# A change to a kernel

A Trainium2 kernel in raw Bass. Each change is traced through the code before it is run; then its result is given, and at the end why.

## The inputs

From the reference program:

~~~python
kernel_name = 'mk_conv_preact_d4_conv_nhwc256_a6b0e0'
~~~

The reference program's inputs, by name, type and shape:

~~~text
x: float32 [1, 64, 64, 256]
L0_conv_W1: float32 [256, 256, 1, 1]
L0_conv_W3: float32 [256, 256, 3, 3]
L0_conv_W5: float32 [256, 256, 5, 5]
L0_conv_Wdw: float32 [768, 1, 3, 3]
L0_conv_Wproj: float32 [256, 256, 1, 1]
L0_conv_temperature: float32 [8, 1, 1]
L1_conv_w1: float32 [3, 3, 256, 256]
L1_conv_b1: float32 [256]
L1_conv_w2: float32 [3, 3, 256, 256]
L1_conv_b2: float32 [256]
L2_conv_offset_w: float32 [3, 3, 256, 27]
L2_conv_offset_b: float32 [1, 1, 1, 27]
L2_conv_dcn_weight: float32 [256, 256, 3, 3]
L3_conv_mask_h: float32 [8, 64, 64]
L3_conv_mask_w: float32 [8, 64, 64]
L3_conv_Wq: float32 [256, 256]
L3_conv_bq: float32 [256]
L3_conv_Wk: float32 [256, 256]
L3_conv_bk: float32 [256]
L3_conv_Wv: float32 [256, 256]
L3_conv_bv: float32 [256]
L3_conv_Wlepe: float32 [5, 5, 1, 256]
L3_conv_blepe: float32 [256]
L3_conv_Wo: float32 [256, 256]
L3_conv_bo: float32 [256]
~~~

## The kernel

This version passes the check below. Parts that the changes do not touch are left out, as marked.

~~~python
import numpy as np
import concourse.bass as bass
from concourse import mybir
from contextlib import ExitStack
F32, F32R, F16 = mybir.dt.float32, mybir.dt.float32r, mybir.dt.float16
I32 = mybir.dt.int32
ALU = mybir.AluOpType
ACT = mybir.ActivationFunctionType
AX = mybir.AxisListType
ds = bass.ds
P = 128
SIDE = 64
PX = SIDE * SIDE
C = 256
CB = C // P
GROUP = 8
CH = 512
ROWS = CH // SIDE
NCH = PX // CH
HEADS, HD = 8, 32
HPB = P // HD
PAD5 = SIDE + 4
PAD3 = SIDE + 2
class Names:
# ... lines 25 to 28 left out
    def ps(self, name, shape, dt=F32):
        return self.stack.enter_context(self.nc.psum_tensor(f"{self.stage}_{name}", shape, dt))
# ... lines 31 to 38 left out
        self.stats = n.sb("gn_stats", [P, CB, NCH, 6])
# ... lines 40 to 44 left out
        self.scale = n.sb("gn_scale", [P, CB])
        self.shift = n.sb("gn_shift", [P, CB])
        self.step = n.sem("gn_step")
# ... lines 48 to 101 left out
VW = HD
# ... lines 103 to 110 left out
WINO_SLOTS = 4
# ... lines 112 to 127 left out
    for u, (blk, pair) in enumerate(units):
# ... lines 129 to 142 left out
        if step in ("sums", "turn"):
# ... lines 144 to 188 left out
        start, _, engine, step = min((max(clock[engine], ready(step, *q[0])), place, engine, step)
                                     for engine, steps in queues.items()
                                     for place, (step, q) in enumerate(steps.items()) if q)
        at = queues[engine][step].pop(0)
# ... lines 193 to 195 left out
def conv_qkv(nc, x_dram, gm_dram, wq_dram, wk_dram, wv_dram, wdw_dram, heads_dram, pick_dram, ident_dram, q_dram,
             parts_dram, vt_dram):
    with ExitStack() as stack:
# ... lines 199 to 214 left out
        vt = stage[:, :].rearrange("p (h m c) -> p h m c", h=HPB, c=VW)
        gm = n.sb("group_mean", [P, P])
        ident = n.sb("ident", [P, P])
# ... lines 218 to 271 left out
        with nc.Block() as block:
# ... lines 273 to 311 left out
            def _(pe):
                pe.wait_ge(consts, 16 * CONSTS)
                gn.tensor_join(pe, pb[:, 0, 0:CB * 2], gm[:, :])
                def piece(i, part):
                    u, h = divmod(i, 2)
                    blk, pair = units[u]
                    side = taps_x(blk)
                    ib, e = divmod(part, 2)
                    slot = (2 * u + ib) % WINO_SLOTS
# ... lines 321 to 368 left out
                def turn(j, at):
                    if j == 0:
                        pe.wait_ge(united, len(normed_halves))
                    if at != ON_TENSOR:
                        pe.wait_ge(deep, at + 1)
                    for c in range(TC):
                        if at == ON_TENSOR:
                            pe.wait_ge(m_copied, copies_of_conv + c + 1)
                        if j:
                            pe.wait_ge(v_kept, TC * (j - 1) + c + 1)
                        for t in range(TC):
                            mm = pe.transpose(pb[:, c, t * P:(t + 1) * P],
                                              work[:, at % 2, c * CH + t * P:c * CH + (t + 1) * P], ident[:, :])
                        mm.then_inc(v_turned, 1)
# ... lines 383 to 405 left out
            def _(act):
# ... lines 407 to 446 left out
                def keep_v(j, at):
# ... lines 448 to 453 left out
                    for c in range(TC):
# ... lines 455 to 457 left out
                        act.activation(vt[:, :, c * TC:(c + 1) * TC, :].rearrange("p h m c -> p m h c"),
                                       pb[:, c, :].rearrange("p (m h c) -> p m h c", h=HPB, c=HD), ACT.Identity).then_inc(v_kept, 1)
                        act.wait_ge(v_kept, k + 1)
                        act.dma_start(out[blk[1], :, :, m * (TC * VW):(m + 1) * (TC * VW)].rearrange("h p (m c) -> p h m c", c=VW),
                                      vt[:, :, c * TC:(c + 1) * TC, :]).then_inc(v_stored, 16)
                for step, *at in order:
# ... lines 464 to 466 left out
                    elif step == "out" and units[at[0] // 2][1]:
# ... lines 468 to 471 left out
                        act.activation(minus[:, i % 2, :], pm[:, i % 2, 1, :], ACT.Identity).then_inc(m_copied, 1)
# ... lines 473 to 481 left out
                    elif step == "diagonal":
# ... lines 483 to 485 left out
                        act.activation(work[:, ON_TENSOR % 2, c * CH:(c + 1) * CH], pm[:, c // 2, c % 2, :],
                                       ACT.Identity).then_inc(m_copied, 1)
# ... lines 488 to 491 left out
            def _(dve):
                count = 0
# ... lines 494 to 512 left out
                def weights(u, ib):
                    blk, pair = units[u]
# ... lines 515 to 519 left out
                    slot = (2 * u + ib) % WINO_SLOTS
                    up_, down, a = ring[:, slot, 0, 0:w], ring[:, slot, 1, 0:w], even[:, 0:w]
                    dve.wait_ge(raw_loaded, 32 * (i + 1))
                    first = up(combine(a, even[:, w:2 * w], p * p, a))
                    slot_free(dve, u)
                    if taps_x(blk) == 5:
                        odd_sum = up(combine(down, odd[:, w:2 * w], p * p, odd[:, 0:w]))
                        dve.wait_ge(own, first)
# ... lines 528 to 581 left out
                def out(i):
                    nonlocal copies, plus_read
                    u, h = divmod(i, 2)
                    blk, pair = units[u]
# ... lines 586 to 601 left out
                    if pair == 1:
                        dve.tensor_tensor(y[0], top, m, ALU.add).then_inc(m_read, 1)
# ... lines 604 to 627 left out
                def tap(at, k):
# ... lines 629 to 637 left out
                    if t == 4:
                        if kind == 0:
                            dve.wait_ge(q_loaded, 16 * (ob + 1))
                        else:
                            dve.wait_ge(own, count)
# ... lines 643 to 663 left out
                def unit_half(j, at):
                    dve.wait_ge(deep, at + 1)
                    dve.wait_ge(spread, j + 1)
                    dve.scalar_tensor_tensor(out=work[:, at % 2, :], in0=work[:, at % 2, :], scalar=UNIT_SCALE,
                                             in1=pb[:, :, :].rearrange("p c n -> p (c n)"), op0=ALU.mult,
                                             op1=ALU.mult).then_inc(united, 1)
# ... lines 670 to 703 left out
NNB = 3
# ... lines 705 to 707 left out
MT = PX // P
def attention(nc, parts_dram, vt_dram, temp_dram, o_dram, sum_dram, ahead):
    with ExitStack() as stack:
# ... lines 711 to 715 left out
        TS = 4
# ... lines 717 to 725 left out
        scale, shift = affine[:, :, 0], affine[:, :, 1]
# ... lines 727 to 738 left out
        added = n.sem("exps_added")
# ... lines 740 to 749 left out
        with nc.Block() as block:
            @block.sync
            def _(sp):
                sp.dma_start(temp[:, :], temp_dram).then_inc(temp_loaded, 16)
                def load(head, s):
                    at = head * HD
                    for i, (a, b) in enumerate(((0, 0), (0, 1), (1, 0), (1, 1))):
                        part = slice(i * HD, (i + 1) * HD)
                        sp.dma_start(qs[part, s, :], parts_dram[0, a, ds(at, HD), :]).then_inc(loaded[s], 16)
                        sp.dma_start(ks[part, s, :], parts_dram[1, b, ds(at, HD), :]).then_inc(loaded[s], 16)
                    sp.dma_start(vs[s][:, :, :].rearrange("p m c -> p (m c)"),
                                 vt_dram[ds(head, 1), :, :].rearrange("h p n -> (h p) n")).then_inc(v_loaded[s], 16)
                def store(head, nb, slot):
                    sp.wait_ge(pv_free, head * NNB + (nb + 3))
                    for c in range(PARTS):
                        sp.dma_start(o_dram[nb * PARTS + c, ds(head, 1), :, :].rearrange("h c n -> (h c) n"),
                                     out[c * HD:(c + 1) * HD, slot, :]).then_inc(stored[slot], 16)
                    sp.dma_start(sum_dram[ds(head, 1), nb, :, :].rearrange("h c n -> (h c) n"),
                                 out[PARTS * HD:PARTS * HD + PARTS, slot, :]).then_inc(stored[slot], 16)
# ... lines 769 to 787 left out
            def _(pe):
# ... lines 789 to 798 left out
                def total(g, slot, i, c):
                    if c == 0:
                        pe.wait_ge(added, g * (FOURS * ADDS) + (1 + (i + 1) * ADDS))
                    pe.matmul(pv[PARTS * HD:P, slot, 0:QC], pick[:, c, :], four[:, i % TS, c, :],
                              start=i == 0 and c == 0, stop=i == FOURS - 1 and c == PARTS - 1).then_inc(totaled, 1)
                def tiles(g, s, nb, s_next, nb_next, next_loaded=None):
                    slot = (s * NNB + nb) % 2
# ... lines 806 to 826 left out
                pe.wait_ge(added, 1)
# ... lines 828 to 846 left out
            def _(act):
                rate = act.alloc_register("exp_scale")
                def exp(g, slot, mt):
                    act.activation(e[:, mt % R, :, :], sc[:, mt % 2, :, 0:QC], ACT.Exp, scale=rate,
                                   bias=cur[:, slot, 1:2]).then_inc(exped, 1)
                def body(g, slot):
                    act.reg_load(rate, scale[0:1, ds(g, 1)].bitcast(I32))
                    act.wait_ge(cur_ready, g + 1)
                    for mt in range(MT):
                        act.wait_ge(scored, g * MT + (mt + 1))
                        if not isinstance(g, int) or g * MT + mt >= R:
                            act.wait_ge(summed, g * MT + (mt + 1 - R))
                            act.wait_ge(added, g * (FOURS * ADDS) + (adds_until(mt) - R // FOUR * ADDS))
                        exp(g, slot, mt)
# ... lines 861 to 866 left out
                for mt in range(LAG - 2):
                    act.wait_ge(scored, NG * MT + mt + 1)
                    act.wait_ge(summed, NG * MT + mt + 1 - R)
                    act.wait_ge(added, NG * FOURS * ADDS + adds_until(mt) - R // FOUR * ADDS)
                    exp(NG, 0, mt)
            @block.vector
            def _(dve):
                dve.wait_ge(temp_loaded, 16)
                dve.tensor_scalar(scale, temp[:, :], 1.0 / (UNIT_SCALE * UNIT_SCALE), None, ALU.mult).then_inc(tstep, 1)
                dve.tensor_scalar(shift, temp[:, :], -1.0, None, ALU.mult).then_inc(tstep, 1)
# ... lines 877 to 879 left out
                dve.tensor_scalar(temp[:, :], shift, -1.0, SCORE_RANGE, ALU.mult, ALU.add).then_inc(tstep, 1)
# ... lines 881 to 886 left out
                dve.memset(four[:, TS - 1, :, :], 0.0).then_inc(added, 1)
                for i in range(2):
                    dve.memset(spare[:, i:i + 1], 0.0).then_inc(pv_free, 1)
                def put(g, slot):
                    dve.tensor_copy(cur[:, slot, :], affine[:, ds(g, 1), :].rearrange("p g a -> p (g a)")).then_inc(cur_ready, 1)
                def add(g, i):
                    t = four[:, i % TS, :, :]
                    at = (i * FOUR) % R
                    done = g * (FOURS * ADDS) + (1 + i * ADDS)
                    dve.wait_ge(exped, g * MT + (i * FOUR + 2))
                    if not isinstance(g, int) or g or i >= TS:
                        dve.wait_ge(totaled, g * (FOURS * PARTS) + (i - TS + 1) * PARTS + PARTS)
                    dve.tensor_tensor(t, e[:, at, :, :], e[:, at + 1, :, :], ALU.add).then_inc(added, 1)
                    for k in (2, 3):
                        dve.wait_ge(exped, g * MT + (i * FOUR + k + 1))
                        dve.wait_ge(added, done + (k - 1))
                        dve.tensor_tensor(t, t, e[:, at + k, :, :], ALU.add).then_inc(added, 1)
                def move(g, slot):
                    dve.wait_ge(totaled, g * (FOURS * PARTS) + (FOURS * PARTS + PARTS))
                    if not isinstance(g, int) or g >= 2:
                        dve.wait_ge(stored[slot], (g - slot) * (8 * STORES))
                    rows = slice(0, PARTS * HD + PARTS)
                    dve.tensor_copy(out[rows, slot, :], pv[rows, slot, 0:QC]).then_inc(pv_free, 1)
                def group(g, slot):
                    for i in range(FOURS):
                        add(g, i)
                        if i == 1:
                            move(g - 1, 1 - slot)
                            put(g + 1, 1 - slot)
# ... lines 916 to 933 left out
def project(nc, o_dram, sum_dram, w_dram, spread_dram, X, gn):
    with ExitStack() as stack:
# ... lines 936 to 945 left out
        ps = n.ps("ps", [P, 2, CB, CH])
# ... lines 947 to 952 left out
        step = n.sem("step")
        projected = n.sem("projected")
        added = n.sem("added")
# ... lines 956 to 965 left out
        with nc.Block() as block:
# ... lines 967 to 977 left out
            def _(dve):
                def add(c):
                    dve.wait_ge(projected, c + 1)
                    for ob in range(CB):
                        xs = X[:, ob, c * CH:(c + 1) * CH]
                        dve.tensor_tensor(xs, ps[:, c % 2, ob, :], xs, ALU.add).then_inc(added, 1)
                    dve.wait_ge(added, CB * (c + 1))
                    for ob in range(CB):
                        gn.chunk_stats(dve, X, ob, c)
# ... lines 987 to 995 left out
                for i, (j, b) in enumerate(units):
# ... lines 997 to 999 left out
                    dve.tensor_tensor(o[:, b, begin:end], o[:, b, begin:end], ps_i[:, i % 4, skip:QC],
                                      ALU.mult).then_inc(step, 1)
# ... lines 1002 to 1009 left out
            def _(pe):
# ... lines 1011 to 1019 left out
                for c in range(NCH):
# ... lines 1021 to 1026 left out
                    if c >= 2:
                        pe.wait_ge(added, 2 * (c - 1))
# ... lines 1029 to 1040 left out
def covariance_gate(nc, gm, eye_dram, w1_dram, b1_dram, w2_dram, b2_dram, X, gn, gn_after):
    with ExitStack() as stack:
# ... lines 1043 to 1067 left out
        at = {}
# ... lines 1069 to 1073 left out
        with nc.Block() as block:
# ... lines 1075 to 1083 left out
            def _(dve):
# ... lines 1085 to 1141 left out
                dve.tensor_scalar(new[:, 0, :], new[:, 0, :], 1.0, None, ALU.add).then_inc(new_ready, 1)
                dve.tensor_tensor(new[:, 1, :], gate, gn.shift[:, :], ALU.mult).then_inc(new_ready, 1)
# ... lines 1144 to 1147 left out
                dve.tensor_scalar(X[:, 1, :], X[:, 1, :], new[:, 0, 1:2], new[:, 1, 1:2], ALU.mult, ALU.add).then_inc(x_ready, 1)
# ... lines 1149 to 1196 left out
            def _(act):
# ... lines 1198 to 1200 left out
                for b in range(CB):
                    act.activation(xc[:, b, :].rearrange("p (y x) -> p y x", x=CROP),
                                   padded(X[:, b, :], SIDE)[:, lo:lo + CROP, lo:lo + CROP], ACT.Identity,
                                   scale=gn.scale[:, b:b + 1], bias=gn.shift[:, b:b + 1]).then_inc(crop, 1)
# ... lines 1205 to 1212 left out
TAPS = 9
TAB = SIDE + 2
TILES = PX // P
OM = 3 * TAPS
def offsets_and_table(nc, gm, ident, ow_dram, ob_dram, base_dram, table_dram, X, IDX, CW, gn, ahead):
    with ExitStack() as stack:
# ... lines 1219 to 1231 left out
        pos, floor, over = (n.sb(k, [P, 2, TILES, TAPS]) for k in ("position", "floor", "over"))
# ... lines 1233 to 1238 left out
        ps_o = n.ps("ps_o", [P, 2, CH])
        ps_t = n.ps("ps_t", [P, 2, CH])
# ... lines 1241 to 1252 left out
        turned = n.sem("turned")
        xt_ready = n.sem("xt_ready")
        kept = [n.sem(f"kept{i}") for i in range(2)]
# ... lines 1256 to 1264 left out
        with nc.Block() as block:
            @block.sync
            def _(sp):
# ... lines 1268 to 1271 left out
                with sp.Fori(0, NCH // 2) as i:
                    for u in range(2):
                        sp.wait_ge(xt_ready, i * 4 + 2 * (u + 1))
                        for q in range(4):
                            dy, dx = divmod(q, 2)
                            for r in range(2):
                                lines = corner[q, ds(i * (2 * ROWS) + (u * ROWS + r + 1 - dy), ROWS // 2, 2), 1 - dx:1 - dx + SIDE, :]
                                sp.dma_start(lines.rearrange("y x c -> x y c"),
                                             xt[r * SIDE:(r + 1) * SIDE, u, :, :]).then_inc(kept[u], 16)
                for u in range(2):
                    sp.wait_ge(kept[u], 16 * 8 * NCH // 2)
# ... lines 1283 to 1304 left out
            def _(act):
                gn.scalar_std(act)
                act.wait_ge(gn.ready, 1)
                for c in range(NCH):
                    for b in range(CB):
                        at = slice(c * CH, (c + 1) * CH)
                        act.activation(xn[:, b, at], X[:, b, at], ACT.Identity, scale=gn.scale[:, b:b + 1],
                                       bias=gn.shift[:, b:b + 1]).then_inc(normed, 1)
                        act.activation(inside(xh, b, c), padded(X[:, b, at], SIDE), ACT.Identity,
                                       scale=gn.scale[:, b:b + 1], bias=gn.shift[:, b:b + 1]).then_inc(high, 1)
                for t in range(2 * NCH):
                    act.wait_ge(turned, t + 1)
                    c, j = divmod(t, 2)
                    if c >= 2:
                        act.wait_ge(kept[c % 2], 16 * 8 * (c // 2))
                    act.activation(xt[:, c % 2, 2 * j:2 * j + 2, :].rearrange("p t c -> p (t c)"), ps_t[:, t % 2, :],
                                   ACT.Identity).then_inc(xt_ready, 1)
# ... lines 1322 to 1326 left out
            def _(pe):
# ... lines 1328 to 1330 left out
                def turn(t):
                    if t >= 2:
                        pe.wait_ge(xt_ready, t - 1)
                    for j in range(2):
                        for b in range(CB):
                            mm = pe.transpose(ps_t[:, t % 2, (j * CB + b) * P:(j * CB + b + 1) * P],
                                              xn[:, b, (2 * t + j) * P:(2 * t + j + 1) * P], ident[:, :])
                    mm.then_inc(turned, 1)
                def turn_om(c):
                    pe.wait_ge(om_ready, c + 1)
                    for t in range(4 * c, 4 * c + 4):
                        h, i = divmod(t, HB)
                        mm = pe.transpose(ps_m[:, h, i * OM:(i + 1) * OM], om[:, c % 2, (t - 4 * c) * P:(t - 4 * c + 1) * P],
                                          ident[0:OM, 0:OM])
                    mm.then_inc(om_turned, 1)
                for c in range(NCH):
# ... lines 1347 to 1349 left out
                    for b in range(CB):
                        for t in range(TAPS):
                            for w, xs in ((owh, xh), (owh, xl), (owl, xh)):
                                mm = pe.matmul(ps_o[0:OM, c % 2, :], w[:, b, t * OM:(t + 1) * OM],
                                               padded(xs[:, b, :], PAD3)[:, c * ROWS + t // 3:c * ROWS + t // 3 + ROWS, t % 3:t % 3 + SIDE],
                                               start=b == 0 and t == 0 and xs is xh and w is owh,
# ... lines 1356 to 1359 left out
                    for t in range(2 * c, 2 * c + 2):
                        turn(t)
                turn_om(NCH - 1)
            @block.vector
            def _(dve):
                gn.vector_affine(dve, ps_gn[:, :])
                dve.wait_ge(loaded, 16 * 3)
                for i, (part, src) in enumerate(((owh, ow), (owl, ow))):
                    if part is owh:
# ... lines 1369 to 1380 left out
                def positions(h):
                    t = half(h)
                    dve.wait_ge(om_turned, NCH // 2 * (h + 1))
                    dve.tensor_copy(omt[:, t, :].rearrange("p t m -> p (t m)"), ps_m[:, h, 0:HB * OM]).then_inc(omt_ready, 1)
                    dve.wait_ge(omt_ready, h + 1)
                    made(dve.tensor_tensor(pos[:, :, t, :], omt[:, t, 0:2 * TAPS].rearrange("p t (a k) -> p k t a", k=2),
                                           base[:, :, :].rearrange("p k (t a) -> p k t a", a=TAPS)[:, :, t, :], ALU.add))
                    made(dve.tensor_scalar(pos[:, :, t, :], pos[:, :, t, :], 0.0, float(SIDE + 1), ALU.max, ALU.min))
                    made(dve.tensor_copy(whole[:, :, t, :], pos[:, :, t, :]))
                    made(dve.tensor_copy(floor[:, :, t, :], whole[:, :, t, :]))
                    made(dve.tensor_tensor(over[:, :, t, :], floor[:, :, t, :], pos[:, :, t, :], ALU.is_gt))
                    made(dve.tensor_tensor(floor[:, :, t, :], floor[:, :, t, :], over[:, :, t, :], ALU.subtract))
                    V.up(dve.tensor_tensor(frac[:, 1, :, t, :], pos[:, :, t, :], floor[:, :, t, :], ALU.subtract))
                    made(dve.scalar_tensor_tensor(out=row_index[:, t, :], in0=floor[:, 0, t, :], scalar=float(TAB),
                                                  in1=floor[:, 1, t, :], op0=ALU.mult, op1=ALU.add))
                    V.up(dve.tensor_copy(IDX[:, :].rearrange("p (t a) -> p t a", a=TAPS)[:, t, :], row_index[:, t, :]))
                    made(dve.tensor_scalar(frac[:, 0, :, t, :], frac[:, 1, :, t, :], -1.0, 1.0, ALU.mult, ALU.add))
                def weights(h):
                    t = half(h)
                    dve.wait_ge(masked, h + 1)
                    for k in range(2):
                        V.up(dve.tensor_tensor(rows_w[:, k, t, :], frac[:, k, 0, t, :], mask[:, t, :], ALU.mult))
                    dve.wait_ge(V.sem, V.value)
                    for q in range(4):
                        V.up(dve.tensor_tensor(CW[:, :, q].rearrange("p (t a) -> p t a", a=TAPS)[:, t, :],
                                               rows_w[:, q // 2, t, :], frac[:, q % 2, 1, t, :], ALU.mult))
                for c in range(NCH):
                    dve.wait_ge(conv, c + 1)
                    if c >= 2:
                        dve.wait_ge(om_turned, c - 1)
                    dve.tensor_scalar(om[:, c % 2, :], ps_o[0:OM, c % 2, :], obias[:, 0:1], None,
                                      ALU.add).then_inc(om_ready, 1)
                    if c == NCH // 2:
                        positions(0)
                    if c == NCH - 2:
                        weights(0)
                positions(1)
                weights(1)
def deform(nc, ident, w, table_dram, X, IDX, CW, gn):
    with ExitStack() as stack:
        n = Names(nc, stack, "dcn")
        GT = 4
        NGR = TILES // GT
# ... lines 1424 to 1435 stand in the diff
        step = n.sem("step")
        turned = n.sem("turned")
# ... lines 1438 to 1568 stand in the diff
UNITS = SIDE // UNIT
KEY_SCALE = float(HD) ** -0.5
CENTRE = LT // 2
TAPS_ON_TENSOR = (CENTRE, 2, 7, 17, 22, CENTRE - 1, CENTRE + 1)
LOCAL_BESIDE_LINEAR = 5
def tap_area(c, t):
    dy, dx = t // 5 - 2, t % 5 - 2
    y0, y1 = max(c * ROWS, -dy), min((c + 1) * ROWS, SIDE - dy)
    x0, x1 = max(0, -dx), min(SIDE, SIDE - dx)
    return dy, dx, y0, y1, x0, x1
class LocalConv:
    def __init__(self, n, V_, L):
        self.V_, self.L = V_, L
        self.w = n.sb("w_local", [P, CB, LT])
        self.bias = n.sb("b_local", [P, CB])
        self.diag = n.sb("w_diagonal", [P, CB, len(TAPS_ON_TENSOR), P])
        self.ps = n.ps("ps_local", [P, CH])
        self.diag_ready = n.sem("local_diagonal")
        self.summed = n.sem("local_summed")
        self.begun = n.sem("local_begun")
        self.done = n.sem("local_tap")
        self.count = 0
        rest = [t for t in range(LT) if t not in TAPS_ON_TENSOR]
        self.left = [[(c, t) for i in range(0, NCH, 2) for t in rest for c in (i, i + 1)] for b in range(CB)]
    def diagonals(self, pool, ident):
        for b in range(CB):
            for i, t in enumerate(TAPS_ON_TENSOR):
                pool.tensor_scalar(self.diag[:, b, i, :], ident[:, :], self.w[:, b, t:t + 1], None,
                                   ALU.mult).then_inc(self.diag_ready, 1)
    def chunk_on_tensor(self, pe, b, c):
        k = b * NCH + c
        if k == 0:
            pe.wait_ge(self.diag_ready, CB * len(TAPS_ON_TENSOR))
        else:
            pe.wait_ge(self.begun, k)
        for i, t in enumerate(TAPS_ON_TENSOR):
            dy, dx, y0, y1, x0, x1 = tap_area(c, t)
            mm = pe.matmul(padded(self.ps[:, :], SIDE)[:, y0 - c * ROWS:y1 - c * ROWS, x0:x1], self.diag[:, b, i, :],
                           padded(self.V_[:, b, :], SIDE)[:, y0 + dy:y1 + dy, x0 + dx:x1 + dx],
                           start=i == 0, stop=i == len(TAPS_ON_TENSOR) - 1)
        mm.then_inc(self.summed, 1)
    def begin(self, act, b, c):
        act.wait_ge(self.summed, b * NCH + c + 1)
        act.activation(self.L[:, b, c * CH:(c + 1) * CH], self.ps[:, :], ACT.Identity,
                       bias=self.bias[:, b:b + 1]).then_inc(self.begun, 1)
    def steps(self, dve, b, k):
        for c, t in self.left[b][:k]:
# ... lines 1616 to 1619 left out
            if self.count > 1:
                dve.wait_ge(self.done, self.count - 1)
            dve.scalar_tensor_tensor(out=out, in0=src, scalar=self.w[:, b, t:t + 1], in1=out,
                                     op0=ALU.mult, op1=ALU.add).then_inc(self.done, 1)
            self.count += 1
# ... lines 1625 to 1627 left out
def qkv_linear(nc, gm, w_dram, b_dram, wl_dram, bl_dram, x3_dram, ident, X, Q, K, V_, local, gn, ahead):
    with ExitStack() as stack:
        n = Names(nc, stack, "lin")
        w = n.sb("w", [P, 3, CB, C])
        bias = n.sb("bias", [P, 3, CB])
        xn = n.sb("xn", [P, CB, PX])
        ps_gn = n.ps("ps_gn", [P, CB * 2])
        ps = n.ps("ps", [P, 4, CH])
# ... lines 1636 to 1646 left out
        def wait_moved(eng, i):
            if i in by_act:
                eng.wait_ge(moved_act, by_act.index(i) + 1)
            else:
                eng.wait_ge(moved, by_dve.index(i) + 1)
        with nc.Block() as block:
# ... lines 1653 to 1663 left out
            def _(pool):
                pool.wait_ge(loaded, 16 * 4)
                local.diagonals(pool, ident)
            @block.scalar
            def _(act):
                gn.scalar_std(act)
                act.wait_ge(gn.ready, 1)
                for c in range(NCH):
                    for b in range(CB):
                        act.activation(xn[:, b, c * CH:(c + 1) * CH], X[:, b, c * CH:(c + 1) * CH], ACT.Identity,
                                       scale=gn.scale[:, b:b + 1], bias=gn.shift[:, b:b + 1]).then_inc(normed, 1)
                act.wait_ge(loaded, 16 * 4)
                for i in by_act:
                    c, m, ob = work[i]
                    act.wait_ge(done, i + 1)
                    ins = act.activation((Q, K, V_)[m][:, ob, c * CH:(c + 1) * CH], ps[:, i % 4, :], ACT.Identity,
                                         bias=bias[:, m, ob:ob + 1])
                    if m == 0 and ob == 0:
# ... lines 1682 to 1684 left out
                        ins = act.activation(turned_lines(X[:, 1, :])[:, :, c * ROWS:(c + 1) * ROWS],
                                             padded(ps[:, i % 4, :], SIDE).rearrange("p y x -> p x y"), ACT.Identity,
# ... lines 1687 to 1707 left out
            def _(dve):
                gn.vector_affine(dve, ps_gn[:, :])
                dve.wait_ge(loaded, 16 * 4)
                for i in by_dve:
# ... lines 1712 to 1714 left out
                    dve.tensor_scalar(out, ps[:, i % 4, :], bias[:, m, ob:ob + 1], KEY_SCALE if m == 1 else 1.0,
                                      ALU.add, ALU.mult).then_inc(moved, 1)
# ... lines 1717 to 1720 left out
def axial_attention(nc, ident, mask, x3_dram, Q, K, V_, L, local, ahead):
    with ExitStack() as stack:
# ... lines 1723 to 1733 left out
        ps_t = n.ps("ps_t", [P, 2, CH])
        ps_v = n.ps("ps_v", [P, 2, CH])
# ... lines 1736 to 1742 left out
        turned = n.sem("turned")
# ... lines 1744 to 1748 left out
        added = n.sem("lines_added")
# ... lines 1750 to 1760 left out
        with nc.Block() as block:
# ... lines 1762 to 1768 left out
            def _(pe):
# ... lines 1770 to 1801 left out
                def turn(i):
                    pe.wait_ge(probs, i + 1)
                    if i >= 2:
                        pe.wait_ge(moved, i - 1)
                    for t in range(4):
                        mm = pe.transpose(ps_t[:, i % 2, t * P:(t + 1) * P], e[:, i % R, t * P:(t + 1) * P], ident[:, :])
                    mm.then_inc(turned, 1)
                def values(i):
# ... lines 1810 to 1812 left out
                    if j == 0:
# ... lines 1814 to 1817 left out
                        if units - rows:
                            pe.wait_ge(added, 2 * (units - rows))
                    for g in range(8):
                        for r in range(2):
                            at = group_line(u, g, r)
                            k = slice((at % 2) * SIDE, (at % 2 + 1) * SIDE)
                            slot = (at % UNIT) // 2
# ... lines 1825 to 1843 left out
            def _(act):
                def exp(i):
                    act.wait_ge(maxed, i + 1)
                    if i >= R:
                        act.wait_ge(turned, i - R + 1)
# ... lines 1849 to 1853 left out
                def move(i):
                    act.wait_ge(turned, i + 1)
                    if i >= 2:
                        act.wait_ge(product, i - 1)
                    act.activation(pt[:, i % 2, :], ps_t[:, i % 2, :], ACT.Identity).then_inc(moved, 1)
                def lines(i):
                    p, u, j = items[i]
                    act.wait_ge(product, i + 1)
                    for par in range(2):
                        dst = v1[:, :].rearrange("p (x y) -> p y x", y=SIDE)[:, u * UNIT + par:(u + 1) * UNIT:2, :]
                        act.activation(dst, ps_v[:, par, :].rearrange("p (y x) -> p y x", x=SIDE), ACT.Identity).then_inc(line, 1)
                def permute(dst, src, u):
                    act.activation(turned_lines(dst)[:, u * UNIT:(u + 1) * UNIT, :],
                                   padded(src, SIDE).rearrange("p y x -> p x y")[:, u * UNIT:(u + 1) * UNIT, :],
                                   ACT.Identity).then_inc(permuted, 1)
# ... lines 1869 to 1883 left out
                for p in range(len(passes)):
# ... lines 1885 to 1888 left out
                    for g in range(TILES // 4):
                        act.wait_ge(v_turned, p * (TILES // 4) + g + 1)
                        act.activation(turned_v[:, 4 * g:4 * g + 4, :].rearrange("p t c -> p (t c)"), ps_t[:, g % 2, :],
                                       ACT.Identity).then_inc(v_moved, 1)
# ... lines 1893 to 1905 left out
            def _(dve):
                def first(i):
# ... lines 1908 to 1913 left out
                    dve.tensor_tensor(sv, ps_s[:, i % SS, :].rearrange("p (g k) -> p g k", k=SIDE),
                                      mask[:, d, b * HPB + j, :].unsqueeze(1).to_broadcast([P, 8, SIDE]),
                                      ALU.add).then_inc(masked, 1)
# ... lines 1917 to 1919 left out
                def second(i):
# ... lines 1921 to 1925 left out
                    dve.tensor_tensor(ev, ev, sm[:, i % R, :].unsqueeze(2).to_broadcast([P, 8, SIDE]),
                                      ALU.mult).then_inc(probs, 1)
                def add_lines(i):
# ... lines 1929 to 1931 left out
                    dve.wait_ge(local.done, local.count)
                    dve.wait_ge(product, i + 1)
                    for par in range(2):
                        dst = L[:, b, :].rearrange("p (y x) -> p x y", x=SIDE)[:, u * UNIT + par:(u + 1) * UNIT:2, :]
                        dve.tensor_tensor(dst, ps_v[:, par, :].rearrange("p (x y) -> p x y", y=SIDE), dst, ALU.add).then_inc(added, 1)
                    dve.wait_ge(added, 2 * (b * UNITS + u + 1))
# ... lines 1938 to 1957 left out
def output(nc, w, bias, out_dram, L, x, y):
    with ExitStack() as stack:
        n = Names(nc, stack, "out")
        ps = n.ps("ps", [P, 4, CH])
# ... lines 1962 to 1965 left out
        with nc.Block() as block:
# ... lines 1967 to 1983 left out
            def _(dve):
                for i, (c, ob) in enumerate(work):
                    dve.wait_ge(done, i + 1)
                    at = slice(c * CH, (c + 1) * CH)
                    dve.scalar_tensor_tensor(out=y[:, ob, at], in0=ps[:, i % 4, :], scalar=bias[:, ob:ob + 1],
                                             in1=x[:, ob, at], op0=ALU.add, op1=ALU.add).then_inc(ready, 1)
def conv_preact_kernel(nc, ins, out):
    q0 = nc.dram_tensor("q_before_depthwise", (CB, P, PX), F32, kind="Internal").ap()
    parts = nc.dram_tensor("unit_parts", (2, 2, C, PX), F16, kind="Internal").ap()
    vt = nc.dram_tensor("v_turned", (HEADS, P, MT * VW), F32, kind="Internal").ap()
# ... lines 1994 to 1999 left out
    with ExitStack() as stack:
        n = Names(nc, stack, "image")
        X = n.sb("x", [P, CB, PX])
        gm = n.sb("group_mean", [P, P])
        ident = n.sb("identity", [P, P])
# ... lines 2005 to 2011 left out
        with ExitStack() as inner:
            n = Names(nc, inner, "corners")
            IDX = n.sb("index", [P, TILES * TAPS], I32)
            CW = n.sb("weight", [P, TILES * TAPS, 4])
# ... lines 2016 to 2033 left out
def _laid_out(a):
# ... lines 2035 to 2042 left out
    tile, part, tap = np.meshgrid(np.arange(TILES), np.arange(P), np.arange(TAPS))
# ... lines 2044 to 2090 left out
~~~

## The check

Each version is built for the chip and then run in the instruction-level simulator with its race detector on. The run must end, and the outputs must be finite and agree with the reference within bounds. A version can fail by a data race, a semaphore race, a deadlock, NaN or inf, wrong values, a read of memory that it has not written, or a refusal by the build. The simulator fills memory that was never written with NaN and refuses most reads of bytes that still belong to an earlier tile.

## Change 1, to the kernel above

~~~diff
--- before.py
+++ after.py
@@ -1424,12 +1424,14 @@
         GS = 15
         BATCH = 3
         VS = 6
-        TS = 3
-        BEHIND = 3
+        BANKS = 2
+        BEHIND = 2
+        PAIRS_IN_GROUP = GT * TAPS // 2
         g = n.sb("gathered", [P, GS, 4 * C])
         val = n.sb("val", [P, VS, C])
         vt = n.sb("val_turned", [P, 2, TAPS, CB, GT * P])
-        ps_t = n.ps("ps_t", [P, TS, 2 * CB, P])
+        ps_v = n.ps("ps_v", [P, BANKS, 2, C])
+        ps_t = n.ps("ps_t", [P, BANKS, 2, CB, P])
         ps_o = n.ps("ps_o", [P, 2, CB, CH])
         got = [n.sem(f"gathered{i}") for i in range(GS // BATCH)]
         first = n.sem("first_product")
@@ -1438,131 +1440,131 @@
         kept = n.sem("turned_moved")
         product = n.sem("product")
         added = n.sem("added")
-        def groups(body):
-            for gr in range(NGR):
-                body(gr, gr % 2)
-        def interpolated(count):
-            return 3 * count + (2 if count % 2 else 0)
+        STEPS = 6
+        def wait_gathered(eng, m):
+            eng.wait_ge(got[m % GS // BATCH], (m // GS + 1) * BATCH * 16)
         with nc.Block() as block:
             @block.gpsimd
             def _(pool):
                 for m in range(TILES * TAPS):
                     if m % BATCH == 0 and m >= GS:
-                        pool.wait_ge(step, interpolated(m - GS + BATCH))
+                        pool.wait_ge(step, STEPS * ((m - GS + BATCH + 1) // 2))
                     pool.indirect_dma_start(g[:, m % GS, :], None, table_dram,
                                             bass.IndirectOffsetOnAxis(ap=IDX[:, m:m + 1], axis=0)).then_inc(
                                                 got[m % GS // BATCH], 16)
-            def wait_gathered(eng, m):
-                eng.wait_ge(got[m % GS // BATCH], (m // GS + 1) * BATCH * 16)
             @block.scalar
             def _(act):
-                def pair(t2, gt, gslot):
-                    for u in range(2):
-                        for k in range(TAPS):
-                            i = u * TAPS + k
-                            m = t2 * (2 * TAPS) + i
-                            wait_gathered(act, m)
-                            if m >= VS:
-                                act.wait_ge(turned, m - (VS - 1))
-                            act.activation(val[:, i % VS, :], g[:, m % GS, 0:C], ACT.Identity,
-                                           scale=CW[:, m:m + 1, 0]).then_inc(first, 1)
-                            if i >= BEHIND:
-                                move(t2, i - BEHIND, gt, gslot)
-                    for i in range(2 * TAPS - BEHIND, 2 * TAPS):
-                        move(t2, i, gt, gslot)
-                def move(t2, i, gt, gslot):
-                    u, k = divmod(i, TAPS)
-                    act.wait_ge(turned, t2 * (2 * TAPS) + (i + 1))
-                    at = (gt + u) * P
-                    act.activation(vt[:, gslot, k, :, at:at + P], ps_t[:, i % TS, 0:CB, :], ACT.Identity).then_inc(kept, 1)
-                def group(gr, slot):
-                    if gr >= 2:
+                def first_products(p):
+                    if p >= BANKS:
+                        act.wait_ge(step, STEPS * (p - BANKS + 1))
+                    for h in range(2):
+                        m = 2 * p + h
+                        wait_gathered(act, m)
+                        act.activation(ps_v[:, p % BANKS, h, :], g[:, m % GS, 0:C], ACT.Identity,
+                                       scale=CW[:, m:m + 1, 0]).then_inc(first, 1)
+                def move(p):
+                    gr, at = divmod(2 * p, GT * TAPS)
+                    (gt, k), (gt2, k2) = divmod(at, TAPS), divmod(at + 1, TAPS)
+                    if at == 0 and gr >= 2:
                         act.wait_ge(product, gr - 1)
-                    for h in range(GT // 2):
-                        pair(gr * (GT // 2) + h, 2 * h, slot)
-                groups(group)
+                    act.wait_ge(turned, p + 1)
+                    if gt == gt2:
+                        act.activation(vt[:, gr % 2, k:k + 2, :, gt * P:(gt + 1) * P], ps_t[:, p % BANKS, :, :, :],
+                                       ACT.Identity).then_inc(kept, 1)
+                    else:
+                        act.activation(vt[:, gr % 2, k, :, gt * P:(gt + 1) * P], ps_t[:, p % BANKS, 0, :, :], ACT.Identity)
+                        act.activation(vt[:, gr % 2, k2, :, gt2 * P:(gt2 + 1) * P], ps_t[:, p % BANKS, 1, :, :],
+                                       ACT.Identity).then_inc(kept, 1)
+                for p in range(NGR * PAIRS_IN_GROUP):
+                    first_products(p)
+                    if p >= BEHIND:
+                        move(p - BEHIND)
+                for p in range(NGR * PAIRS_IN_GROUP - BEHIND, NGR * PAIRS_IN_GROUP):
+                    move(p)
             @block.vector
             def _(dve):
                 waiting = [(b, c) for c in range(NCH - 2) for b in range(CB)]
                 def stats(b, c):
                     dve.wait_ge(added, CB * (c + 1))
                     gn.chunk_stats(dve, X, b, c)
-                def pair(t2):
-                    for i in range(0, 2 * TAPS, 2):
-                        if waiting and i % 4 == 2 and waiting[0][1] + 2 <= t2 // (GT // 2) >= NGR - 2:
-                            stats(*waiting.pop(0))
-                        m = t2 * (2 * TAPS) + i
-                        for q in range(1, 4):
-                            for k in range(2):
-                                if q == 1:
-                                    dve.wait_ge(first, m + (k + 1))
-                                else:
-                                    dve.wait_ge(step, m * 3 + (2 * q - 3 + k))
-                                v = val[:, (i + k) % VS, :]
-                                dve.scalar_tensor_tensor(out=v, in0=g[:, (m + k) % GS, q * C:(q + 1) * C],
-                                                         scalar=CW[:, m + k:m + k + 1, q], in1=v,
-                                                         op0=ALU.mult, op1=ALU.add).then_inc(step, 1)
-                def add(gr, slot):
+                def interpolate(p):
+                    for q in range(1, 4):
+                        for h in range(2):
+                            m = 2 * p + h
+                            if q == 1:
+                                dve.wait_ge(first, m + 1)
+                            else:
+                                dve.wait_ge(step, p * STEPS + 2 * q - 3 + h)
+                            if q == 3 and m >= VS and h == 0:
+                                dve.wait_ge(turned, p + 1 - VS // 2)
+                            v = ps_v[:, p % BANKS, h, :]
+                            dve.scalar_tensor_tensor(out=val[:, m % VS, :] if q == 3 else v,
+                                                     in0=g[:, m % GS, q * C:(q + 1) * C], scalar=CW[:, m:m + 1, q], in1=v,
+                                                     op0=ALU.mult, op1=ALU.add).then_inc(step, 1)
+                def add(gr):
                     for ob in range(CB):
                         dve.wait_ge(product, gr + 1)
                         xs = X[:, ob, gr * CH:(gr + 1) * CH]
-                        dve.tensor_tensor(xs, ps_o[:, slot, ob, :], xs, ALU.add).then_inc(added, 1)
-                def group(gr, slot):
-                    for h in range(GT // 2):
-                        t2 = gr * (GT // 2) + h
-                        pair(t2)
+                        dve.tensor_tensor(xs, ps_o[:, gr % 2, ob, :], xs, ALU.add).then_inc(added, 1)
+                for gr in range(NGR):
+                    for at in range(PAIRS_IN_GROUP):
+                        if waiting and gr >= NGR - 2 and at % 2 == 1 and waiting[0][1] + 2 <= gr:
+                            stats(*waiting.pop(0))
+                        interpolate(gr * PAIRS_IN_GROUP + at)
                     if gr:
-                        add(gr - 1, 1 - slot)
-                groups(group)
+                        add(gr - 1)
                 for b, c in waiting + [(b, NCH - 2) for b in range(CB)]:
                     stats(b, c)
-                add(NGR - 1, 1)
+                add(NGR - 1)
                 for b in range(CB):
                     stats(b, NCH - 1)
                 gn.channel_moments(dve)
                 gn.vector_moments(dve)
             @block.tensor
             def _(pe):
-                def turn(gr, gt, k):
-                    i = (gt % 2) * TAPS + k
-                    m = gr * (GT * TAPS) + (gt * TAPS + k)
-                    pe.wait_ge(step, interpolated(m + 1))
-                    if m >= TS:
-                        pe.wait_ge(kept, m - (TS - 1))
-                    for b in range(CB):
-                        mm = pe.transpose(ps_t[:, i % TS, b, :], val[:, i % VS, b * P:(b + 1) * P], ident[:, :])
+                def turn(p):
+                    pe.wait_ge(step, STEPS * (p + 1))
+                    if p >= BANKS:
+                        pe.wait_ge(kept, p + 1 - BANKS)
+                    for h in range(2):
+                        for b in range(CB):
+                            mm = pe.transpose(ps_t[:, p % BANKS, h, b, :], val[:, (2 * p + h) % VS, b * P:(b + 1) * P],
+                                              ident[:, :])
                     mm.then_inc(turned, 1)
-                def product_part(gr, slot, part, k):
+                def product_part(gr, i):
+                    part, k = divmod(i, TAPS)
                     ob, b = divmod(part, CB)
-                    if part == 0 and k == 0:
-                        pe.wait_ge(kept, (gr + 1) * (GT * TAPS))
+                    if i == 0:
+                        pe.wait_ge(kept, (gr + 1) * PAIRS_IN_GROUP)
                         if gr >= 2:
                             pe.wait_ge(added, (gr - 1) * CB)
-                    mm = pe.matmul(ps_o[:, slot, ob, :], w[:, b, k, ob * P:(ob + 1) * P], vt[:, slot, k, b, :],
+                    mm = pe.matmul(ps_o[:, gr % 2, ob, :], w[:, b, k, ob * P:(ob + 1) * P], vt[:, gr % 2, k, b, :],
                                    start=b == 0 and k == 0, stop=b == CB - 1 and k == TAPS - 1)
-                    if part == GT - 1 and k == TAPS - 1:
+                    if i == GT * TAPS - 1:
                         mm.then_inc(product, 1)
                 def last_products(gt):
-                    pe.wait_ge(kept, ((NGR - 1) * GT + gt + 1) * TAPS)
+                    pe.wait_ge(kept, (NGR - 1) * PAIRS_IN_GROUP + ((gt + 1) * TAPS + 1) // 2)
                     if gt == 0:
                         pe.wait_ge(added, (NGR - 2) * CB)
                     at = slice(gt * P, (gt + 1) * P)
                     for ob in range(CB):
                         for b in range(CB):
                             for k in range(TAPS):
-                                mm = pe.matmul(ps_o[:, 1, ob, at], w[:, b, k, ob * P:(ob + 1) * P], vt[:, 1, k, b, at],
+                                mm = pe.matmul(ps_o[:, (NGR - 1) % 2, ob, at], w[:, b, k, ob * P:(ob + 1) * P],
+                                               vt[:, (NGR - 1) % 2, k, b, at],
                                                start=b == 0 and k == 0, stop=b == CB - 1 and k == TAPS - 1)
                     if gt == GT - 1:
                         mm.then_inc(product, 1)
-                def group(gr, slot):
-                    for gt in range(GT):
-                        for k in range(TAPS):
-                            turn(gr, gt, k)
-                            if gr:
-                                product_part(gr - 1, 1 - slot, gt, k)
-                            if gr == NGR - 1 and gt and k == BEHIND + 1:
+                for gr in range(NGR):
+                    for at in range(PAIRS_IN_GROUP):
+                        turn(gr * PAIRS_IN_GROUP + at)
+                        if gr:
+                            for i in range(2 * at, 2 * at + 2):
+                                product_part(gr - 1, i)
+                        if gr == NGR - 1:
+                            gt, over = divmod(2 * at - 2 * BEHIND - 2, TAPS)
+                            if gt >= 1 and over < 2:
                                 last_products(gt - 1)
-                groups(group)
                 last_products(GT - 1)
 LT = 25
 UNIT = 16
~~~

### Trace

1. Hunks in order.
- Allocation: `TS` goes. `BANKS = 2`, `BEHIND = 2` and `PAIRS_IN_GROUP = 18` arrive. New PSUM `ps_v [P, 2, 2, C]`. `ps_t` becomes `[P, 2, 2, CB, P]`.
- Helpers: `groups` and `interpolated` go, `STEPS = 6` arrives, and `wait_gathered` moves up.
- Pool: the reuse wait on `step` for `g` is counted in pairs.
- ACT: first products go to `ps_v` instead of `val`. One move per pair goes from `ps_t` to `vt`, and a pair that straddles two tiles is split in two.
- DVE: q=1 and q=2 run in place in `ps_v`. q=3 writes `val[m % 6]` and waits on `turned`.
- PE: `turn` works per pair, the `kept` thresholds are in pairs, `product_part` takes a flat index, and `last_products` gets a new trigger.

2. PSUM space. `ps_v` takes 2\*2\*256\*4 = 4096 B, two banks, one bank per `p % BANKS`. `ps_t` takes 2\*2\*2\*128\*4 = 4096 B, two banks. `ps_o` takes 2\*2\*512\*4 = 8192 B, four banks. The sum is 16384 B, exactly the eight banks. Does an outer scope hold PSUM? The printed image scope allocates only SBUF tensors, and its remainder is left out. On the printed lines it fits. SBUF does not grow.

3. Operand legality. ACT writes fp32 into PSUM, which is allowed. `scalar_tensor_tensor` takes `in0=g` from SBUF and `in1=v` from PSUM, one PSUM tensor input only, with `CW[:, m:m + 1, q]` as a pointer scalar in SBUF. The output is PSUM or SBUF fp32. All tensors start at partition 0. The transpose reads `val` in SBUF. Legal.

4. Pool reuse of `g`. At m=15 the wait is step >= 6\*((15-15+3+1)//2) = 12, so pairs 0 and 1 (items 0..3) are finished, which covers slots 0..2. At m=18 it is 6\*(7//2) = 18, items 0..5, which covers slots 3..5. At m=285 it is 6\*(274//2) = 822, 137 pairs, items 0..273. The slots needed held 270..272, so they are covered. ACT's read of `g` precedes the DVE steps through `first`. Can it deadlock? The wait at m=15 needs item 3, gathered long before. It does not.

5. DVE's own chain. For p=0: q=1 h=0 waits first>=1, and h=1 waits first>=2. q=2 waits step>=1 and step>=2, q=3 waits step>=3 and step>=4. Each names the completion of the previous operation on the same half. For p=50 the base is 300 and the pattern is the same. Data dependencies inside each half hold.

6. ACT against DVE on `ps_v`, by bytes. `first_products(2)` waits step >= 6\*(2-2+1) = 6, so all of pair 0 is out of bank 0. `first_products(143)` waits 6\*142, so pair 141 is out. Reuse of a bank across pairs is closed.

7. ACT against DVE on `ps_v`, by bank. The two halves `ps_v[:, p % BANKS, 0, :]` and `ps_v[:, p % BANKS, 1, :]` are 1 KiB each and share one 2 KiB bank. Does something keep ACT's write of half 1 apart from DVE's access to half 0?
- ACT for p=0: `wait_gathered` for m=0 is got[0] >= 48. It writes half 0 and first becomes 1. For m=1 it is the same got[0] >= 48, already met. ACT then writes half 1 with `.then_inc(first, 1)`.
- DVE for p=0: `dve.wait_ge(first, m + 1)` with m=0 is first >= 1. It passes as soon as half 0 is written. The operation reads and writes `ps_v[:, 0, 0, :]` in bank 0, all four quadrants.
- ACT's write of half 1 needs no DVE signal, and DVE's operation on half 0 needs only the first increment. Both start from the same event, and each streams 256 elements.

They are unordered accesses by two engines to one bank and the same quadrants. The PSUM page of the Trainium skill states that a ScalarE write with a VectorE read or write in one bank and quadrant raises a collision even on disjoint columns, and that the guard must be by bank. Only h=1 waits first >= 2p+2, which is too late for the operation before it.

8. Does the pattern recur? For p=1, ACT may begin bank 1 immediately, while DVE is on bank 0 for six operations. ACT may finish both halves first, so the overlap there is possible, not certain. No semaphore orders it for any p. p=0 is the sharp case, since DVE is idle at its first wait.

9. `val` reuse. For p=3, h=0, q=3: m=6 >= 6, and the wait is turned >= 3+1-3 = 1, so pair 0 has been transposed from slots 0 and 1. h=1 follows in the same queue. For p=143 it is turned>=141, pair 140. Closed. `turn(p)` waits step >= 6(p+1), after both final writes.

10. `ps_t`. `turn(2)` waits kept>=1, so bank 0 has been moved. `move(0)` waits turned>=1. PE writes bank p%2 only after ACT released it, and ACT reads the bank after the last transpose of that pair. One bank per pair, no sharing.

11. Move indices. For p=4, at=8: (0,8) and (1,0), the split branch. Its first activation has no increment. The PSUM page says ScalarE's queue is strict FIFO, so the increment of the later activation follows the earlier one. For p=0: `k:k + 2` gives [P,2,CB,128] on both sides, order matching. 36 is even, so no pair crosses a group. `at == 0 and gr >= 2` waits product >= gr-1, so group gr-2, which used that `vt` slot, is done.

12. PE products. For gr=1, at=0, product_part(0,0) waits kept>=18, which needs move(17). That comes after `first_products(19)`, which needs step >= 108, satisfied by pairs 0..17. No cycle. 18 turns carry 36 matmuls, i=0..35, and product is incremented once per group.

13. `last_products` triggers, from `divmod(2 * at - 6, 9)`. at=8 gives (1,1) and part 0. at=12 gives (2,0) and part 1. at=17 gives (3,1) and part 2. No other `at` matches, and part 3 comes after the loop. The kept waits are 126+5, 126+9, 126+14 and 126+18, each covering its tile. At at=8, kept 131 needs move(130), behind first_products(132) and step 786, reachable. added >= 12 is group 5's addition at the end of gr=6. Closed.

14. DVE tail. add(6) waits product>=7, incremented at gr=7, i=35. add(7) waits product>=8. At gr=6 stats take c<=4, whose add(4) came at the end of gr=5. Consistent.

15. Weighing. Slots, thresholds, values and progress all close. The one open place is step 7: `dve.wait_ge(first, m + 1)` lets DVE into a bank where ACT is still due to write the other half, already at the first pair. The forecast is a race report for a PSUM bank conflict. The remaining doubt is whether the detector counts disjoint columns of a bank; if it did not, the run would pass.

Verdict before the run: it fails with a data race (chance of passing: 17 in 100).

### Result

The version failed with a data race.

~~~text
PsumBankConflict: PSUM bank conflict (core 0): DVE READ(dcn_ps_v) and the earlier Activation WRITE(dcn_ps_v) both use PSUM bank 0, partitions 0-31, and nothing orders them: the earlier instruction is Activation instruction #973 and engine DVE is only synchronized with Activation instructions through #972.
Prior Instruction I-10293 : ACT Activation wait:S[dcn_gathered0]>=48 out=[dt.float32@dcn_ps_v_set+256:[[1024, 128], [1, 256]]] in=[dt.float32@dcn_gathered_set+1024:[[15360, 128], [1, 256]], 0, dt.float32@corners_weight_set+4:[[1152, 128], [4, 1]], 0] func=ActivationFunctionType.Identity  update:S[dcn_first_product]++1
Current Instruction I-11321 : DVE TensorScalarPtr wait:S[dcn_first_product]>=1 out=[dt.float32@dcn_ps_v_set:[[1024, 128], [1, 256]]] in=[dt.float32@dcn_gathered_set+256:[[15360, 128], [1, 256]], dt.float32@corners_weight_set+1:[[1152, 128], [4, 1]], dt.float32@dcn_ps_v_set:[[1024, 128], [1, 256]]] op0=AluOpType.mult reverse0=False op1=AluOpType.add reverse1=False apply_transpose=False is_tensor_scalar_addr=False is_scalar_tensor_tensor=True is_tensor_tensor_scan=False negate_second_output=False  update:S[dcn_step]++1
~~~

## Trying a fix

Step 7 found this: #973 is ACT's write at `dcn_ps_v_set+256`, half 1 of pair 0. The DVE operation with `dcn_first_product >= 1` is synchronized only through #972, half 0's write. The repair is to make DVE wait for both writes before entering the bank, in every pair.

~~~diff
--- before.py
+++ after.py
@@ -1493,5 +1493,5 @@
                             m = 2 * p + h
                             if q == 1:
-                                dve.wait_ge(first, m + 1)
+                                dve.wait_ge(first, 2 * p + 2)
                             else:
                                 dve.wait_ge(step, p * STEPS + 2 * q - 3 + h)
~~~

With `first >= 2 * p + 2`, both ACT writes of a pair precede DVE's first access to their bank; `STEPS * (p - BANKS + 1)` already keeps ACT out until the earlier pair leaves it. ACT produces both increments without needing DVE's work on that pair, so no cycle appears, and no space or count changes. The remaining risk is a second fault hidden behind this early stop, such as the split move with one increment; the recounted `turned`, `kept` and `product` thresholds hold. Chance of passing: 88 in 100.

The patched version passed the check.

The pass confirms the allocation and the ordering of the patched version, which was not run on a chip. The patch cures the fault: both ACT writes of a pair now precede DVE's first access to their bank. For `h == 1` the threshold is unchanged. What it gives up is only the unsafe overlap of ACT's half 1 with DVE's half 0; the rest of the change stays, and the printed code shows no other place to mend.

## Why change 1 failed

The deciding rule is in the message and in the PSUM page of the Trainium skill: two engines must be ordered by bank and quadrant, not by address.

Before the change ACT wrote each first product to its own slot of `val` in SBUF, where no PSUM bank is shared, so a wait for one item was enough.

The two streams collide on silicon only when they overlap in time. By the same page's measurements, colliding reads then mostly return wrong data, and a colliding ScalarE or VectorE write is mostly dropped unless it collides only with a read.

The trace in hindsight. Step 7 decided it, and step 8 rightly named p=0 as the sharp case. The message settles the doubt in step 15, since the detector does report disjoint columns of one bank. The patched version supports the closures of slots, thresholds and group order in steps 4 to 6 and 9 to 14. Step 2 rested partly on left-out lines for outer PSUM use, and the pass shows that the allocation fits. The trace named no second fault, and the pass showed none.

To carry over. When an intermediate moves from SBUF into PSUM and two halves share a 2 KiB bank, check that any two accesses by different engines to the same bank and quadrant are ordered, even when their columns are disjoint. The consumer's first wait can cover every producer write to the bank, as here, or the producer's later write can wait until the consumer has left the bank.
